# A change to a kernel

A Trainium2 kernel in raw Bass. Each change is traced through the code before it is run; then its result is given, and at the end why.

## The inputs

From the reference program:

~~~python
kernel_name = 'mk_perceiver_d1_seqx_r4_77a807'
~~~

The reference program's inputs, by name, type and shape:

~~~text
x: float32 [64, 32, 256]
ctx_768: float32 [64, 257, 192]
mask_1x1xSxS2_bk0: bool [1, 1, 32, 257]
L0_xattn_ln_gamma: float32 [256]
L0_xattn_ln_beta: float32 [256]
L0_xattn_Wq: float32 [256, 1024]
L0_xattn_Wkv: float32 [192, 2048]
L0_xattn_Wo: float32 [1024, 256]
L0_xattn_bo: float32 [256]
L0_attn_ln_gamma: float32 [256]
L0_attn_ln_beta: float32 [256]
L0_attn_W_qkv: float32 [256, 768]
L0_attn_b_qkv: float32 [768]
L0_attn_W_proj: float32 [256, 256]
L0_attn_b_proj: float32 [256]
L0_ffn_W_r: float32 [256, 256]
L0_ffn_W_k: float32 [256, 256]
L0_ffn_W_v: float32 [256, 256]
L0_ffn_mu_r: float32 [256]
L0_ffn_mu_k: float32 [256]
~~~

## The kernel

This version passes the check below. Parts that the changes do not touch are left out, as marked.

~~~python
from contextlib import ExitStack
import concourse.bass as bass
from concourse import mybir
ALU = mybir.AluOpType
ACT = mybir.ActivationFunctionType
AX = mybir.AxisListType
F32 = mybir.dt.float32
F32R = mybir.dt.float32r
I32 = mybir.dt.int32
U8 = mybir.dt.uint8
P = 128
NB, NQ, DM = 64, 32, 256
NK, DC = 257, 192
NKF = 256
NH, DH = 16, 64
SH, SD = 16, 16
GB = 8
NG = NB // GB
TOK = GB * NQ
XT_TILES = TOK // P
HT = 4
NT = NH // HT
NPAIR = NH // 2
NCTX = 4
EPS = 1e-5
BIG = 3.0e38
MASKED = 1.0e30
# ... lines 28 to 50 stand in the diff
    with ExitStack() as es:
        def sb(name, shape, dt=F32):
# ... lines 53 to 69 left out
        G1, B1, G2, B2, MUR, MUK, MUR1, MUK1 = range(8)
# ... lines 71 to 77 left out
        headm = sb("headm", [P, 8])
# ... lines 79 to 81 left out
        left_h = sb("left_h", [P, 2, NB], F32R)
        left_l = sb("left_l", [P, 2, NB], F32R)
        leftr = sb("leftr", [P, 2, 16, GB])
        cx_in = [sb(f"cx_in{r}", [P, 2, 256]) for r in range(NCTX)]
        cT_h = [sb(f"cT_h{r}", [P, 2, NK + 1], F32R) for r in range(2)]
        cT_l = [sb(f"cT_l{r}", [P, 2, NK + 1], F32R) for r in range(2)]
# ... lines 88 to 95 left out
        prT = sb("prT", [P, 2, NH * NQ])
# ... lines 97 to 101 left out
        xn = sb("xn", [P, 2, DM])
# ... lines 103 to 105 left out
        x1 = sb("x1", [P, 2, DM])
        x2 = x1
        hn = sb("hn", [P, 2, DM])
        hT = sb("hT", [P, 2, TOK])
        q2T = sb("q2T", [P, 2, TOK])
        kT2 = hn
        kM = sb("kM", [P, 2, 8, P])
# ... lines 113 to 121 left out
        st = sb("st", [P, 3, 2, 6])
        mv = sb("mv", [P, 3, 2, 2])
        lw = sb("lw", [P, 3, 4, 2])
        li = sb("li", [P, 3, 2], I32)
        stage = acm[:].rearrange("p h t -> p (h t)")
# ... lines 127 to 136 left out
        probT, ac_main, ac_tail, aux, pre, post = (psum(n) for n in ("probT", "ac_main", "ac_tail", "aux", "pre", "post"))
# ... lines 138 to 143 left out
        x_in, xres_in, stored = sem("x_in"), sem("xres_in"), sem("stored")
        ctx_loaded = [sem(f"ctx_loaded{r}") for r in range(NCTX)]
        left_ready, col_ready = sem("left_ready"), sem("col_ready")
        aux_full, aux_free = sem("aux_full"), sem("aux_free")
        pre_full, pre_free = sem("pre_full"), sem("pre_free")
        post_full, post_free = sem("post_full"), sem("post_free")
        qk_full, qk_upper, qk_split, ctx_upper, kM_ready = (sem(n) for n in ("qk_full", "qk_upper", "qk_split", "ctx_upper", "kM_ready"))
        scores_done, scores_masked, exp_done = sem("scores_done"), sem("scores_masked"), sem("exp_done")
        recip_done, probs_ready, lastp_ready = sem("recip_done"), sem("probs_ready"), sem("lastp_ready")
        probT_full, probT_copied = sem("probT_full"), sem("probT_copied")
        ac_done, acm_copied, act_copied = sem("ac_done"), sem("acm_copied"), sem("act_copied")
        ln_link = [sem(f"ln_link{n}") for n in range(3)]
        ln_ready = [sem(f"ln_ready{n}") for n in range(3)]
# ... lines 157 to 165 left out
        def after(eng, s, value):
            if isinstance(value, int) and value <= 0:
                return
            eng.wait_ge(s, value)
        def alone(eng):
            eng.sem_inc(waits_passed)
        def nth(jobs, name, g):
            return g * len(jobs) + jobs.index(name) + 1
        def groups(eng, group):
            group(0, True, False)
            group(1, True, True)
# ... lines 177 to 190 stand in the diff
        N_WEIGHTS, N_STAGED, N_SMALL, N_SETUP, N_ZEROED = 7, 7, 9, 9, 5
        @block.sync
        def _(sp):
            def load_ctx(b, slot):
                rows = ctx_in[bass.ds(b, 1), 0:NKF, :].rearrange("o (k p) c -> p (o k) c", p=P)
# ... lines 196 to 199 left out
            sp.dma_start(xn[:], token_rows(x_rows, 0)).then_inc(x_in, 16)
            sp.dma_start(wk_main, Wkv[0:P, 0:NH * DH]).then_inc(staged_in, 16)
            sp.dma_start(wk_tail, Wkv[P:DC, 0:NH * DH]).then_inc(staged_in, 16)
            sp.dma_start(left_in[:, 0:DC], ctx_in[:, NKF, :]).then_inc(staged_in, 16)
            sp.dma_start(left_in[:, DC:256], ctx_in[:, NKF, P:DC]).then_inc(staged_in, 16)
# ... lines 205 to 245 left out
            sp.wait_ge(stored, 16 * NG)
        @block.gpsimd
        def _(pool):
# ... lines 249 to 255 left out
            for r in range(2):
                pool.memset(cT_h[r][:, :, NK].bitcast(F32), 0.0)
                last = pool.memset(cT_l[r][:, :, NK].bitcast(F32), 0.0)
# ... lines 259 to 269 stand in the diff
                for t in (2 * half, 2 * half + 1):
                    p = pr[j % 2][:, t, :]
                    last = pool.tensor_scalar(p, p, rsum[:, j % 2, t:t + 1], poison[:, 0:1], ALU.mult, ALU.mult)
                last.then_inc(probs_ready, 1)
                if half == 1:
                    if j == 0:
                        after(pool, aux_full, g * len(AUX))
                    pool.wait_ge(probs_ready, 2 * (g * GB + j) + 2)
                    alone(pool)
                    pool.tensor_copy(lastp[:, :, j], pr[j % 2][:, :, NKF]).then_inc(lastp_ready, 1)
            def job(name, g):
                if name == "XB":
                    pool.wait_ge(xres_in, 16 * (g + 1))
# ... lines 283 to 302 stand in the diff
            def group(g, has_pre, has_post):
# ... lines 304 to 330 stand in the diff
            pe.wait_ge(staged_in, 16 * N_STAGED)
            pe.transpose(banks[0][:, 0:NB], left_in[:, 0:P], ident[0:NB, 0:NB])
# ... lines 333 to 354 left out
            def pre_job(name, g):
                after(pe, pre_free, nth(PRE, name, g) - 1)
                if name == "XT":
                    after(pe, qk_split, g * len(QK))
                if name == "XT":
                    pe.wait_ge(ln_ready[0], g + 1)
                    last = transposes(pre, xn)
                else:
                    n = int(name[1])
                    for i in range(2):
                        for k in range(2):
                            last = pe.matmul(pre[:, i * TOK:(i + 1) * TOK], wq[:, k, (2 * n + i) * P:(2 * n + i + 1) * P],
                                             xnT[:, k, :], start=(k == 0), stop=(k == 1))
                last.then_inc(pre_full, 1)
# ... lines 369 to 417 left out
            def prob_transposes(g, j, half):
                n = 2 * (g * GB + j) + half
                pe.wait_ge(probs_ready, n + 1)
                after(pe, probT_copied, n)
                for m in range(2):
                    for i in range(2):
                        last = pe.transpose(probT[:, m * 256 + i * P:m * 256 + (i + 1) * P],
                                            pr[j % 2][:, 2 * half + i, m * P:(m + 1) * P], ident[:])
                last.then_inc(probT_full, 1)
            def weigh(g, j):
                pe.wait_ge(probT_copied, 2 * (g * GB + j) + 2)
                after(pe, acm_copied, g * GB + j)
                after(pe, act_copied, g * GB + j)
                c = cx_in[j % NCTX]
                for m in range(2):
                    pe.matmul(ac_main[:], c[:, m, 0:P], prT[:, m, :], start=(m == 0), stop=(m == 1))
                    by_pair = prT[:, m, :].rearrange("p (n r q) -> p n r q", r=2, q=NQ)
                    for r in range(2):
                        last = pe.matmul(ac_tail[r * 64:r * 64 + 64, 0:TOK], c[:, m, P:DC], by_pair[:, :, r, :],
                                         start=(m == 0), stop=(m == 1))
                last.then_inc(ac_done, 1)
            def post_job(name, g):
                if name not in POST:
# ... lines 441 to 447 stand in the diff
                        pe.wait_ge(acm_copied, (g + 1) * GB)
                        pe.wait_ge(act_copied, (g + 1) * GB)
                        pe.wait_ge(aux_free, (g + 1) * len(AUX))
                    for i in range(2):
                        p, half = 2 * n + i, slice(i * TOK, (i + 1) * TOK)
                        for r in range(2):
                            pe.matmul(post[r * 64:r * 64 + 64, half], wvn[:, (2 * p + r) * DH:(2 * p + r + 1) * DH],
# ... lines 455 to 521 left out
                elif name == "FV":
                    pe.wait_ge(ka_ready, g + 1)
                    for a in range(2):
                        for k in range(2):
# ... lines 526 to 567 stand in the diff
        @block.scalar
        def _(act):
            act.wait_ge(setup_full, 1)
            act.activation(left[:].rearrange("p k b -> p (k b)"), banks[0][:, 0:2 * NB], ACT.Copy)
            act.activation(left_h[:].rearrange("p k b -> p (k b)"), banks[0][:, 0:2 * NB], ACT.Copy).then_inc(left_upper, 1)
            for n, w in enumerate((wrT, wkT, wvT)):
                act.wait_ge(setup_full, 6 + n)
                act.activation(w[:].rearrange("p k d -> p (k d)"), banks[5 + n][:], ACT.Copy).then_inc(setup_copied, 1)
            act.wait_ge(small_in, 16 * N_SMALL)
            def pre_job(name, g):
                act.wait_ge(pre_full, nth(PRE, name, g))
                if name == "XT":
                    for k in range(2):
                        last = act.activation(xnT[:, k, :], pre[:, k * TOK:(k + 1) * TOK], ACT.Identity,
                                              bias=cols[:, B1, k:k + 1], scale=cols[:, G1, k:k + 1])
                else:
                    n = int(name[1])
                    last = act.activation(qT[:, 2 * n:2 * n + 2, :].rearrange("p n t -> p (n t)"), pre[:], ACT.Copy)
                last.then_inc(pre_free, 1)
            def qk_copy(n, g):
                act.wait_ge(qk_full, g * len(QK) + n + 1)
                kind, p = QK[n]
                src = qk_bank[n % 3][:].rearrange("p (i b q) -> p b i q", i=2, q=NQ)
                if kind == "main":
                    dst = qk_h[:, :, 2 * p * NQ:(2 * p + 2) * NQ].rearrange("p b (i q) -> p b i q", q=NQ)
                    act.activation(dst, src, ACT.Copy).then_inc(qk_upper, 1)
                else:
                    for r in range(2):
                        rows = slice(r * 64, r * 64 + 64)
# ... lines 597 to 606 stand in the diff
                    after(act, probT_full, 2 * (g * GB + j - 1))
# ... lines 608 to 630 stand in the diff
                if name[:2] == "OT":
                    n = int(name[2])
                    last = act.activation(qT[:, 2 * n:2 * n + 2, :].rearrange("p n t -> p (n t)"), post[:], ACT.Copy)
                elif name == "T2":
                    for k in range(2):
                        last = act.activation(hT[:, k, :], post[:, k * TOK:(k + 1) * TOK], ACT.Identity,
                                              bias=cols[:, B2, k:k + 1], scale=cols[:, G2, k:k + 1])
# ... lines 638 to 647 left out
                elif name == "T4":
                    for k in range(2):
                        last = act.activation(cvT[:, k, :], post[:, k * TOK:(k + 1) * TOK], ACT.Identity, bias=bcol[:, 4 + k:5 + k])
                elif name == "T3":
                    last = act.activation(x3T[:, :, :, 1:NQ + 1], post[:].rearrange("p (k b q) -> p k b q", k=2, q=NQ), ACT.Copy)
                elif name == "FK":
# ... lines 654 to 689 stand in the diff
        @block.vector
        def _(dve):
            dve.wait_ge(ident_made, 2)
            dve.tensor_reduce(headm[:], ident[:].rearrange("p (h d) -> p h d", d=16), AX.X, ALU.add).then_inc(consts_made, 1)
            dve.tensor_reduce(seqm[:], ident[0:NQ, 0:NQ].rearrange("p (t b) -> p b t", b=GB), AX.X, ALU.add).then_inc(consts_made, 1)
            dve.tensor_reduce(leftm[:], ident[:].rearrange("p (r t b) -> p t r b", r=4, b=GB), AX.X, ALU.add).then_inc(consts_made, 1)
            dve.wait_ge(mask_in, 64)
            dve.tensor_reduce(poison[:, 1:2], mraw[:], AX.X, ALU.max).then_inc(consts_made, 1)
            dve.tensor_scalar(mbias[:], mraw[:], -MASKED, MASKED, ALU.mult, ALU.add).then_inc(consts_made, 1)
# ... lines 699 to 701 left out
            dve.tensor_tensor(poison[:, 0:1], poison[:, 0:1], poison[:, 1:2], ALU.mult).then_inc(setup_copied, 1)
            dve.wait_ge(left_upper, 1)
            dve.tensor_tensor(left_l[:].rearrange("p k b -> p (k b)"), banks[0][:, 0:2 * NB],
                              left_h[:].rearrange("p k b -> p (k b)"), ALU.subtract).then_inc(setup_copied, 1)
            dve.wait_ge(zeroed, 2)
            for n in range(4):
                dve.wait_ge(setup_full, 2 + n)
                src = banks[1 + n][:, 0:2 * DC].rearrange("p (i c) -> p i c", i=2)
                for r in range(2):
                    half = slice(r * 64, r * 64 + 64)
                    dst = nwk[half].rearrange("p (n r) c -> p n r c", r=2)[:, 2 * n:2 * n + 2, r, :]
# ... lines 713 to 745 stand in the diff
                src = qk_bank[n % 3][:].rearrange("p (i b q) -> p b i q", i=2, q=NQ)
                if kind == "main":
                    upper, dst = (t[:, :, 2 * p * NQ:(2 * p + 2) * NQ].rearrange("p b (i q) -> p b i q", q=NQ) for t in (qk_h, qk_l))
                    dve.tensor_tensor(dst, src, upper, ALU.subtract).then_inc(qk_split, 1)
                else:
                    heads = qk_t[:, :, 2 * p * NQ:(2 * p + 4) * NQ].rearrange("p b (i r q) -> p b i r q", r=2, q=NQ)
                    for r in range(2):
# ... lines 753 to 762 stand in the diff
                after(dve, exp_done, n - 1)
                alone(dve)
                dve.tensor_tensor_reduce(sm[:, t % 2, :], score[t % 2][:, 0:NK], mbias[:], DH ** -0.5, BIG,
                                         ALU.add, ALU.min, nmx[:, j % 2, t:t + 1]).then_inc(scores_masked, 1)
            def reciprocals(g, j, half):
# ... lines 768 to 777 stand in the diff
                                ac_tail[:, 0:TOK].rearrange("p (n q) -> p n q", q=NQ)).then_inc(act_copied, 1)
            def aux_job(name, g):
                if name[:2] == "LV":
                    n = int(name[2])
                    dve.wait_ge(aux_full, nth(AUX, name, g))
                    keep = leftm[:, 2 * n:2 * n + 2].rearrange("p t r -> p (t r)").unsqueeze(2).broadcast_to([P, 8, DH])
                    dve.tensor_tensor(lv[:, 8 * n:8 * n + 8, :], aux[:].rearrange("p (h d) -> p h d", d=DH), keep,
                                      ALU.mult).then_inc(aux_free, 1)
                elif name == "LT":
                    dve.wait_ge(aux_full, nth(AUX, name, g))
                    for r in range(4):
                        own = aux[0:NQ, r * NQ:(r + 1) * NQ].unsqueeze(1).broadcast_to([NQ, GB, NQ])
                        last = dve.tensor_tensor(spread[r * NQ:(r + 1) * NQ], own,
# ... lines 791 to 797 stand in the diff
                elif name in ("WO0", "WO1"):
                    a = int(name[2])
                    dve.wait_ge(post_full, nth(POST, name, g))
# ... lines 801 to 818 stand in the diff
                    rows = post[:].rearrange("p (h k) -> p h k", k=NQ)
                    dve.tensor_reduce(smx[:, a, :], rows, AX.X, ALU.max).then_inc(smx_ready, 1)
                    dve.wait_ge(smx_ready, 2 * g + a + 1)
                    dve.tensor_tensor(sc[:, a], rows, smx[:, a, :].unsqueeze(2).broadcast_to([P, SH, NQ]),
                                      ALU.subtract).then_inc(post_free, 1)
                elif name[:2] == "SM":
                    a = int(name[2])
                    dve.wait_ge(sexp_done, 2 * g + a + 1)
                    dve.tensor_reduce(ssm[:, a, :], sc[:, a], AX.X, ALU.add).then_inc(ssum_done, 1)
# ... lines 828 to 831 left out
                elif name == "VR":
                    dve.wait_ge(post_full, nth(POST, name, g))
# ... lines 834 to 837 left out
                    last.then_inc(post_free, 1)
                elif name == "PJ":
                    dve.wait_ge(post_full, nth(POST, name, g))
# ... lines 841 to 855 stand in the diff
                            last = dve.scalar_tensor_tensor(out=mix[:, 2 * s + k, :].rearrange("p (b q) -> p b q", q=NQ),
                                                            in0=x3T[:, k, :, 1:NQ + 1], scalar=cols[:, mu, k:k + 1],
                                                            in1=mixt[:, 2 * s + k, :].rearrange("p (b q) -> p b q", q=NQ),
                                                            op0=ALU.mult, op1=ALU.add)
                    last.then_inc(mixed, 1)
                elif name == "FR":
                    dve.wait_ge(post_full, nth(POST, name, g))
                    after(dve, y_ready, g)
                    dve.tensor_scalar(er.rearrange("p a c -> p (a c)"), post[:], EXP_MAX, None, ALU.max).then_inc(post_free, 1)
                elif name == "SG":
                    dve.wait_ge(er_exp, g + 1)
                    dve.tensor_scalar(er, er, 1.0, None, ALU.add).then_inc(er_one, 1)
                    dve.wait_ge(er_one, g + 1)
                    dve.reciprocal(er, er).then_inc(r_ready, 1)
                elif name == "FV":
                    dve.wait_ge(post_full, nth(POST, name, g))
# ... lines 872 to 924 stand in the diff
_OUTS = [((NB, NQ, DM), "float32")]
def kernel(**inputs):
# ... lines 927 to 932 left out
    for name in _INS:
        a = _np.ascontiguousarray(inputs[name])
        arrays[f"in_{name}_dram"] = a
        args.append(nc.dram_tensor(f"in_{name}_dram", a.shape, _mybir.dt.from_np(a.dtype), kind="ExternalInput").ap())
    for i, (shape, dtype) in enumerate(_OUTS):
        dt = _mybir.dt.from_np(_np.dtype(dtype))
        args.append(nc.dram_tensor(f"out_{i}_dram", shape, dt, kind="ExternalOutput").ap())
# ... lines 940 to 942 left out
~~~

## The check

Each version is built for the chip and then run in the instruction-level simulator with its race detector on. The run must end, and the outputs must be finite and agree with the reference within bounds. A version can fail by a data race, a semaphore race, a deadlock, NaN or inf, wrong values, a read of memory that it has not written, or a refusal by the build. The simulator fills memory that was never written with NaN and refuses most reads of bytes that still belong to an earlier tile.

## Change 1, to the kernel above

~~~diff
--- before.py
+++ after.py
@@ -28,23 +28,30 @@
 EXP_MAX = -87.0
 RSQRT_SEED = float(0x5F3759DF)
 NEWTON = 3
-AUX = [f"CT{j}" for j in range(GB)] + ["LV0", "LV1", "LT"]
 QK = [job for p in range(0, NPAIR, 2) for job in (("main", p), ("main", p + 1), ("tail", p))]
-PRE = ["XT", "Q0", "Q1", "Q2", "Q3"]
-POST = ["OT0", "OT1", "OT2", "OT3", "WO0", "WO1", "T2", "QT", "KT", "VR", "SC0", "SC1",
-        "PT0", "PT1", "PV", "T4", "PJ", "T3", "FR", "FK", "FV"]
-GAPS = [
-    [["XB", "OT0"], [], ["OT1"], [], ["OT2"], [], ["OT3"], []],
-    [["WO0"], [], [], ["WO1"], [], ["LN1"], [], []],
-    [["T2"], [], ["XT"], [], ["QT"], ["Q0"], [], ["KT"]],
-    [["KM0"], ["VR"], [], ["SC0"], ["Q1", "KM1"], [], ["SC1"], ["SM0"]],
-    [["SM1"], ["Q2"], [], ["PT0"], [], ["PT1"], [], ["PV"]],
-    [[], ["Q3"], ["T4"], [], ["PJ"], [], [], []],
-    [["T3"], ["MIX"], [], [], ["FR"], ["LV0"], ["FK"], []],
-    [["LV1"], ["SG"], [], ["FV"], [], [], [], []],
+STEPS = [
+    "CT XB OT0 S0 A0 R1 N1 P0 OT1 S1 A1 S2 R0 OT2 P1 A2 N0 S3 OT3 A3 AC A4".split(),
+    "CT WO0 S0 R1 N1 P0 S1 WO1 S2 R0 P1 B0 N0 S3 B1 AC B2".split(),
+    "CT B3 B4 S0 R1 T2 N1 P0 XT S1 S2 R0 QT P1 N0 X1 Q0 S3 AC KT".split(),
+    "CT KM0 S0 R1 VR N1 P0 KM1 S1 SC0 S2 E0 R0 Q1 P1 KM2 N0 S3 KM3 SC1 AC SM0 E1 W0".split(),
+    "CT SM1 W1 S0 R1 Q2 N1 P0 S1 PT0 S2 R0 P1 PT1 N0 S3 AC PV".split(),
+    "CT S0 R1 Q3 N1 P0 T4 S1 S2 R0 PJ P1 C0 N0 S3 C1 AC C2".split(),
+    "CT C3 C4 T3 S0 R1 M0 N1 P0 M1 S1 S2 R0 FR P1 LV0 N0 EZ S3 FK KA AC".split(),
+    "LV1 S0 R1 SG N1 P0 S1 FV YO S2 R0 P1 N0 S3 AC".split(),
+    "R1 N1 K0 P0 K1 K2 P1 K3 K4 K5 AC K6 LT K7 CT K8 K9 K10 K11".split(),
 ]
-TILE_AT = {1: 0, 3: 1, 4: 2, 6: 3}
-HALF_AT = {2: 0, 5: 1}
+FLOW = [name for step in STEPS for name in step]
+AUX = ["CT0"]
+for j, step in enumerate(STEPS[:GB]):
+    AUX += [f"CT{j + 1}" if name == "CT" else name for name in step if name in ("CT", "LV0", "LV1")]
+AUX.append("LT")
+PRE = [name for name in FLOW if name in ("XT", "Q0", "Q1", "Q2", "Q3")]
+POST = [name for name in FLOW if name in (
+    "OT0", "OT1", "OT2", "OT3", "WO0", "WO1", "T2", "QT", "KT", "VR", "SC0", "SC1", "PT0", "PT1", "PV", "T4",
+    "PJ", "T3", "FR", "FK", "FV")]
+FOR_PRE = PRE + ["A0", "A1", "A2", "A3", "A4"] + [f"K{n}" for n in range(len(QK))]
+CORE = ("CT", "S0", "S1", "S2", "S3", "R0", "R1", "N0", "N1", "P0", "P1", "AC", "LV0", "LV1", "LT")
+ON_DVE = ("OT1", "OT3", "P0")
 LN_LINKS = 5 + 3 * NEWTON
 def perceiver_layer(nc, x, ctx_in, mask, g1, be1, Wq, Wkv, Wo, bo, g2, be2, Wqkv, bqkv, Wproj, bproj,
                     Wr, Wk, Wv, mur, muk, out):
@@ -177,14 +184,24 @@
             with eng.Fori(2, NG - 1) as g:
                 group(g, True, True)
             group(NG - 1, False, True)
-        def jobs_at(j, piece, has_pre, has_post):
-            for name in GAPS[j][piece]:
-                if name in PRE or name == "LN1":
-                    if has_pre:
-                        yield name
-                elif name in AUX:
-                    yield name
-                elif has_post:
+        def group_jobs(g, has_pre, has_post):
+            for j, step in enumerate(STEPS):
+                for name in step:
+                    if name in CORE:
+                        if not (j == 0 and name in ("R1", "N1", "P0", "P1", "AC")) and not (j == GB and name == "CT" and not has_pre):
+                            yield j, name, g
+                    elif name in FOR_PRE:
+                        if has_pre:
+                            yield j, name, g + 1
+                    elif has_post:
+                        yield j, name, g - 1
+        def next_sequence(g, j):
+            return g * GB + j + 1 if j < GB else (g + 1) * GB
+        def next_context(g, j):
+            return (f"CT{j + 1}", g) if j < GB - 1 else ("CT0", g + 1)
+        def closing_jobs():
+            for name in FLOW:
+                if name not in CORE and name not in FOR_PRE:
                     yield name
         es.enter_context(nc.allow_non_contiguous_dma(reason="per-channel vectors, one element to a partition"))
         block = es.enter_context(nc.Block())
@@ -259,11 +276,12 @@
             last.then_inc(zeroed, 1)
             pool.memset(vb[:], 0.0).then_inc(zeroed, 1)
             pool.memset(x3T[:, :, :, 0], 0.0).then_inc(zeroed, 1)
-            def columns(g, j):
-                after(pool, scores_done, g * GB * NT + (j - 1) * NT)
+            def columns(b, name):
+                after(pool, scores_done, (b - 1) * NT)
                 alone(pool)
-                pool.tensor_copy(cT_h[j % 2][:, :, NKF], left_h[:, :, bass.ds(g * GB + j, 1)].rearrange("p k o -> p (k o)"))
-                pool.tensor_copy(cT_l[j % 2][:, :, NKF], left_l[:, :, bass.ds(g * GB + j, 1)].rearrange("p k o -> p (k o)")).then_inc(col_ready, 1)
+                r = int(name[2]) % 2
+                pool.tensor_copy(cT_h[r][:, :, NKF], left_h[:, :, bass.ds(b, 1)].rearrange("p k o -> p (k o)"))
+                pool.tensor_copy(cT_l[r][:, :, NKF], left_l[:, :, bass.ds(b, 1)].rearrange("p k o -> p (k o)")).then_inc(col_ready, 1)
             def normalise(g, j, half):
                 pool.wait_ge(recip_done, 2 * (g * GB + j) + half + 1)
                 alone(pool)
@@ -283,20 +301,20 @@
                     for a in range(2):
                         last = pool.tensor_tensor(xb[:, a, :], xb[:, a, :], bo_row[:], ALU.add)
                     last.then_inc(xb_ready, 1)
-                elif name == "T2":
+                elif name == "X1":
                     pool.wait_ge(post_free, nth(POST, "WO1", g))
                     for a in range(2):
                         last = pool.tensor_tensor(xb[:, a, :], x1[:, a, :], bp_row[:], ALU.add)
                     last.then_inc(x1b_ready, 1)
-                elif name in ("SM0", "SM1"):
-                    a = int(name[2])
+                elif name in ("W0", "W1"):
+                    a = int(name[1])
                     pool.wait_ge(srecip_done, 2 * g + a + 1)
                     pool.tensor_tensor(sc[:, a], sc[:, a], rs2[:, a, :].unsqueeze(2).broadcast_to([P, SH, NQ]),
                                        ALU.mult).then_inc(p2_ready, 1)
-                elif name == "FK":
+                elif name == "KA":
                     pool.wait_ge(post_free, nth(POST, "FK", g))
                     pool.tensor_tensor(ka, kr, kr, ALU.mult).then_inc(ka_ready, 1)
-                elif name == "FV":
+                elif name == "YO":
                     pool.wait_ge(post_free, nth(POST, "FV", g))
                     after(pool, stored, 16 * g)
                     pool.tensor_tensor(yo[:], er, x2[:], ALU.add).then_inc(y_ready, 1)
@@ -304,27 +322,21 @@
                 after(pool, aux_full, g * len(AUX))
                 alone(pool)
                 pool.tensor_copy(leftr[:], left[:, :, bass.ds(g * GB, GB)].unsqueeze(2).broadcast_to([P, 2, 16, GB])).then_inc(left_ready, 1)
-                columns(g, 0)
-                for j in range(GB):
-                    for piece in range(8):
-                        if piece == 0 and j < GB - 1:
-                            columns(g, j + 1)
-                        if piece == 2 and j > 0:
-                            normalise(g, j - 1, 1)
-                        if piece == 5:
-                            normalise(g, j, 0)
-                        for name in jobs_at(j, piece, has_pre, has_post):
-                            job(name, g - 1)
-                normalise(g, GB - 1, 1)
+                for j, name, own in group_jobs(g, has_pre, has_post):
+                    if name == "CT":
+                        columns(next_sequence(g, j), next_context(g, j)[0])
+                    elif name in ("N0", "N1"):
+                        half = int(name[1])
+                        normalise(g, j - half, half)
+                    else:
+                        job(name, own)
             pool.wait_ge(setup_copied, N_SETUP)
             pool.wait_ge(consts_made, 7)
             pool.wait_ge(weights_in, 16 * N_WEIGHTS)
+            columns(0, "CT0")
             groups(pool, group)
-            for j in range(GB):
-                for piece in range(8):
-                    for name in jobs_at(j, piece, False, True):
-                        if name not in AUX:
-                            job(name, NG - 1)
+            for name in closing_jobs():
+                job(name, NG - 1)
         @block.tensor
         def _(pe):
             pe.wait_ge(ident_made, 2)
@@ -441,7 +453,7 @@
                     return
                 after(pe, post_free, nth(POST, name, g) - 1)
                 if name[:2] == "SC":
-                    pe.wait_ge(kM_ready, 2 * g + int(name[2]) + 1)
+                    pe.wait_ge(kM_ready, 4 * g + 2 * int(name[2]) + 2)
                 if name[:2] == "OT":
                     n = int(name[2])
                     if n == 0:
@@ -526,42 +538,29 @@
                             last = pe.matmul(post[:, a * DM:(a + 1) * DM], ka[:, k, a * P:(a + 1) * P], wvT[:, k, :],
                                              start=(k == 0), stop=(k == 1))
                 last.then_inc(post_full, 1)
-            def job(name, g):
-                if name in PRE:
-                    pre_job(name, g + 1)
-                elif name in AUX:
-                    aux_job(name, g)
-                else:
-                    post_job(name, g - 1)
             def group(g, has_pre, has_post):
-                aux_job("CT0", g)
-                for j in range(GB):
-                    for piece in range(8):
-                        if piece == 0 and j < GB - 1:
-                            aux_job(f"CT{j + 1}", g)
-                        elif piece in TILE_AT:
-                            scores(g, j, TILE_AT[piece])
-                        elif piece in HALF_AT and j > 0:
-                            prob_transposes(g, j - 1, HALF_AT[piece])
-                        elif piece == 7 and j > 0:
-                            weigh(g, j - 1)
-                        for name in jobs_at(j, piece, has_pre, has_post):
-                            job(name, g)
-                for n in range(len(QK)):
-                    if n == 1:
-                        prob_transposes(g, GB - 1, 0)
-                    if n == 3:
-                        prob_transposes(g, GB - 1, 1)
-                    if n == 6:
-                        weigh(g, GB - 1)
-                    if n == 7:
-                        aux_job("LT", g)
-                    if has_pre:
-                        qk_job(n, g + 1)
+                for j, name, own in group_jobs(g, has_pre, has_post):
+                    if name == "CT":
+                        aux_job(*next_context(g, j))
+                    elif name in ("LV0", "LV1", "LT"):
+                        aux_job(name, g)
+                    elif name in ("S0", "S1", "S2", "S3"):
+                        scores(g, j, int(name[1]))
+                    elif name in ("P0", "P1"):
+                        prob_transposes(g, j - 1, int(name[1]))
+                    elif name == "AC":
+                        weigh(g, j - 1)
+                    elif name in PRE:
+                        pre_job(name, own)
+                    elif name[0] == "K" and name in FOR_PRE:
+                        qk_job(int(name[1:]), own)
+                    else:
+                        post_job(name, own)
             for name in PRE:
                 pre_job(name, 0)
             for n in range(len(QK)):
                 qk_job(n, 0)
+            aux_job("CT0", 0)
             groups(pe, group)
             for name in POST:
                 post_job(name, NG - 1)
@@ -597,10 +596,11 @@
                         dst = qk_t[rows, :, 2 * p * NQ:(2 * p + 4) * NQ].rearrange("p b (i r q) -> p b i r q", r=2, q=NQ)[:, :, :, r]
                         last = act.activation(dst, src[rows], ACT.Copy)
                     last.then_inc(qk_upper, 1)
-            def context(g, j):
-                act.wait_ge(aux_full, nth(AUX, f"CT{j}", g))
-                after(act, scores_done, g * GB * NT + (j - 1) * NT)
-                act.activation(cT_h[j % 2][:, :, 0:NKF], aux[:].rearrange("p (k m) -> p k m", k=2), ACT.Copy).then_inc(ctx_upper, 1)
+            def context(b, name, g):
+                act.wait_ge(aux_full, nth(AUX, name, g))
+                after(act, scores_done, (b - 1) * NT)
+                r = int(name[2]) % 2
+                act.activation(cT_h[r][:, :, 0:NKF], aux[:].rearrange("p (k m) -> p k m", k=2), ACT.Copy).then_inc(ctx_upper, 1)
             def exponent(g, j, t):
                 act.wait_ge(scores_masked, g * GB * NT + j * NT + t + 1)
                 if t == 0:
@@ -608,23 +608,26 @@
                     after(act, lastp_ready, g * GB + j - 1)
                 act.activation(pr[j % 2][:, t, :], sm[:, t % 2, :], ACT.Exp, bias=nmx[:, j % 2, t:t + 1], scale=-1.0,
                                accum_out=ssum[:, j % 2, t:t + 1]).then_inc(exp_done, 1)
-            def prob_copy(g, j):
-                act.wait_ge(probT_full, 2 * (g * GB + j) + 2)
-                act.activation(prT[:, :, 256:512], probT[:].rearrange("p (m c) -> p m c", m=2), ACT.Copy).then_inc(probT_copied, 1)
+            def prob_copy(g, j, half):
+                act.wait_ge(probT_full, 2 * (g * GB + j) + half + 1)
+                if half == 0:
+                    after(act, ac_done, g * GB + j)
+                act.activation(prT[:, :, half * 256:(half + 1) * 256], probT[:].rearrange("p (m c) -> p m c", m=2),
+                               ACT.Copy).then_inc(probT_copied, 1)
             def weighed(g, j):
                 act.wait_ge(ac_done, g * GB + j + 1)
                 act.activation(acm[:, :, j * NQ:(j + 1) * NQ], ac_main[:].rearrange("p (h q) -> p h q", q=NQ),
                                ACT.Copy).then_inc(acm_copied, 1)
             def post_job(name, g):
-                if name not in ("OT0", "OT2", "T2", "QT", "KT", "SC0", "SC1", "PT0", "PT1", "PV", "T4", "T3", "FK", "FR"):
+                if name in ON_DVE or name not in ("OT0", "OT1", "OT2", "OT3", "T2", "QT", "KT", "E0", "E1", "PT0", "PT1", "PV", "T4", "T3", "FK", "EZ"):
                     return
-                if name[:2] == "SC":
-                    a = int(name[2])
-                    act.wait_ge(post_free, nth(POST, name, g))
+                if name in ("E0", "E1"):
+                    a = int(name[1])
+                    act.wait_ge(post_free, nth(POST, f"SC{a}", g))
                     act.activation(sc[:, a], sc[:, a], ACT.Exp, scale=float(SD) ** -0.5).then_inc(sexp_done, 1)
                     return
-                if name == "FR":
-                    act.wait_ge(post_free, nth(POST, name, g))
+                if name == "EZ":
+                    act.wait_ge(post_free, nth(POST, "FR", g))
                     act.activation(er, er, ACT.Exp, scale=-1.0).then_inc(er_exp, 1)
                     return
                 act.wait_ge(post_full, nth(POST, name, g))
@@ -654,36 +657,28 @@
                     after(act, ka_ready, g)
                     last = act.activation(kr.rearrange("p k t -> p (k t)"), post[:], ACT.Relu)
                 last.then_inc(post_free, 1)
-            def job(name, g):
-                if name in PRE:
-                    pre_job(name, g + 1)
-                elif name not in AUX:
-                    post_job(name, g - 1)
             def group(g, has_pre, has_post):
-                context(g, 0)
-                for j in range(GB):
-                    for piece in range(8):
-                        if piece == 0 and j < GB - 1:
-                            context(g, j + 1)
-                        elif piece in TILE_AT:
-                            exponent(g, j, TILE_AT[piece])
-                        elif piece == 5 and j > 0:
-                            prob_copy(g, j - 1)
-                        elif piece == 7 and j > 0:
-                            weighed(g, j - 1)
-                        for name in jobs_at(j, piece, has_pre, has_post):
-                            job(name, g)
-                for n in range(len(QK)):
-                    if n == 3:
-                        prob_copy(g, GB - 1)
-                    if n == 6:
-                        weighed(g, GB - 1)
-                    if has_pre:
-                        qk_copy(n, g + 1)
+                for j, name, own in group_jobs(g, has_pre, has_post):
+                    if name == "CT":
+                        context(next_sequence(g, j), *next_context(g, j))
+                    elif name in ("S0", "S1", "S2", "S3"):
+                        exponent(g, j, int(name[1]))
+                    elif name in ("P0", "P1"):
+                        if name not in ON_DVE:
+                            prob_copy(g, j - 1, int(name[1]))
+                    elif name == "AC":
+                        weighed(g, j - 1)
+                    elif name in PRE:
+                        pre_job(name, own)
+                    elif name[0] == "K" and name in FOR_PRE:
+                        qk_copy(int(name[1:]), own)
+                    elif name not in CORE:
+                        post_job(name, own)
             for name in PRE:
                 pre_job(name, 0)
             for n in range(len(QK)):
                 qk_copy(n, 0)
+            context(0, "CT0", 0)
             groups(act, group)
             for name in POST:
                 post_job(name, NG - 1)
@@ -713,33 +708,42 @@
                     dve.tensor_scalar(dst, src[half, :, 0:P], -1.0, None, ALU.mult)
                     last = dve.tensor_scalar(nwkt[half, 2 * n:2 * n + 2, r * 64:r * 64 + 64], src[half, :, P:DC], -1.0, None, ALU.mult)
                 last.then_inc(setup_copied, 1)
-            def layer_norm(n, g, src, dst, scale, shift):
-                links = [0]
-                def link(ins):
-                    links[0] += 1
-                    ins.then_inc(ln_link[n], 1)
-                    dve.wait_ge(ln_link[n], g * LN_LINKS + links[0])
+            def layer_norm(n, stage, g, src, dst, scale, shift):
+                def linked(i):
+                    dve.wait_ge(ln_link[n], g * LN_LINKS + i)
                 w, y, q = lw[:, n, 0, :], lw[:, n, 1, :], lw[:, n, 2, :]
-                dve.bn_stats(st[:, n, 0, :], src[:, 0, :])
-                link(dve.bn_stats(st[:, n, 1, :], src[:, 1, :]))
-                alone(dve)
-                dve.bn_aggr(mv[:, n, 0, :], st[:, n, 0, :])
-                link(dve.bn_aggr(mv[:, n, 1, :], st[:, n, 1, :]))
-                link(dve.tensor_scalar(w, mv[:, n, :, 1], scale, shift, ALU.mult, ALU.add))
-                link(dve.tensor_scalar(li[:, n, :], w.bitcast(I32), 1, None, ALU.logical_shift_right))
-                link(dve.tensor_scalar(y.bitcast(I32), li[:, n, :], -1.0, RSQRT_SEED, ALU.mult, ALU.add))
-                for _ in range(NEWTON):
-                    link(dve.tensor_tensor(q, y, y, ALU.mult))
-                    link(dve.scalar_tensor_tensor(out=q, in0=q, scalar=-0.5, in1=w, op0=ALU.mult, op1=ALU.mult))
-                    link(dve.scalar_tensor_tensor(out=y, in0=q, scalar=1.5, in1=y, op0=ALU.add, op1=ALU.mult))
-                assert links[0] == LN_LINKS
-                for a in range(2):
-                    last = dve.tensor_scalar(dst[:, a, :], src[:, a, :], mv[:, n, a, 0:1], y[:, a:a + 1],
-                                             ALU.subtract, ALU.mult)
-                last.then_inc(ln_ready[n], 1)
-            def norm_input(g):
-                dve.wait_ge(x_in, 16 * (g + 1))
-                layer_norm(0, g, xn, xn, 1.0 + EPS, EPS * EPS)
+                if stage == 0:
+                    dve.bn_stats(st[:, n, 0, :], src[:, 0, :])
+                    dve.bn_stats(st[:, n, 1, :], src[:, 1, :]).then_inc(ln_link[n], 1)
+                    linked(1)
+                    alone(dve)
+                    dve.bn_aggr(mv[:, n, 0, :], st[:, n, 0, :])
+                    dve.bn_aggr(mv[:, n, 1, :], st[:, n, 1, :]).then_inc(ln_link[n], 1)
+                elif stage < 4:
+                    if stage == 1:
+                        linked(2)
+                        dve.tensor_scalar(w, mv[:, n, :, 1], scale, shift, ALU.mult, ALU.add).then_inc(ln_link[n], 1)
+                        linked(3)
+                        dve.tensor_scalar(li[:, n, :], w.bitcast(I32), 1, None, ALU.logical_shift_right).then_inc(ln_link[n], 1)
+                        linked(4)
+                        dve.tensor_scalar(y.bitcast(I32), li[:, n, :], -1.0, RSQRT_SEED, ALU.mult, ALU.add).then_inc(ln_link[n], 1)
+                    i = 5 + 3 * (stage - 1)
+                    linked(i)
+                    dve.tensor_tensor(q, y, y, ALU.mult).then_inc(ln_link[n], 1)
+                    linked(i + 1)
+                    dve.scalar_tensor_tensor(out=q, in0=q, scalar=-0.5, in1=w, op0=ALU.mult, op1=ALU.mult).then_inc(ln_link[n], 1)
+                    linked(i + 2)
+                    dve.scalar_tensor_tensor(out=y, in0=q, scalar=1.5, in1=y, op0=ALU.add, op1=ALU.mult).then_inc(ln_link[n], 1)
+                else:
+                    linked(LN_LINKS)
+                    for a in range(2):
+                        last = dve.tensor_scalar(dst[:, a, :], src[:, a, :], mv[:, n, a, 0:1], y[:, a:a + 1],
+                                                 ALU.subtract, ALU.mult)
+                    last.then_inc(ln_ready[n], 1)
+            def norm_input(stage, g):
+                if stage == 0:
+                    dve.wait_ge(x_in, 16 * (g + 1))
+                layer_norm(0, stage, g, xn, xn, 1.0 + EPS, EPS * EPS)
             def qk_lower(n, g):
                 dve.wait_ge(qk_upper, g * len(QK) + n + 1)
                 kind, p = QK[n]
@@ -753,10 +757,11 @@
                         own, other = slice(r * 64, r * 64 + 64), slice(64 - r * 64, 128 - r * 64)
                         last = dve.tensor_tensor(heads[other, :, :, r], src[own], heads[own, :, :, r], ALU.subtract)
                     last.then_inc(qk_split, 1)
-            def ctx_lower(g, j):
-                dve.wait_ge(ctx_upper, g * GB + j + 1)
-                dve.tensor_tensor(cT_l[j % 2][:, :, 0:NKF], aux[:].rearrange("p (k m) -> p k m", k=2),
-                                  cT_h[j % 2][:, :, 0:NKF], ALU.subtract).then_inc(aux_free, 1)
+            def ctx_lower(b, name, g):
+                dve.wait_ge(ctx_upper, b + 1)
+                r = int(name[2]) % 2
+                dve.tensor_tensor(cT_l[r][:, :, 0:NKF], aux[:].rearrange("p (k m) -> p k m", k=2),
+                                  cT_h[r][:, :, 0:NKF], ALU.subtract).then_inc(aux_free, 1)
             def mask_scores(g, j, t):
                 n = g * GB * NT + j * NT + t
                 dve.wait_ge(scores_done, n + 1)
@@ -768,10 +773,11 @@
                 dve.wait_ge(exp_done, g * GB * NT + j * NT + 2 * half + 2)
                 s = slice(2 * half, 2 * half + 2)
                 dve.reciprocal(rsum[:, j % 2, s], ssum[:, j % 2, s]).then_inc(recip_done, 1)
-            def prob_copy(g, j):
-                dve.wait_ge(probT_full, 2 * (g * GB + j) + 1)
-                after(dve, ac_done, g * GB + j)
-                dve.tensor_copy(prT[:, :, 0:256], probT[:].rearrange("p (m c) -> p m c", m=2)).then_inc(probT_copied, 1)
+            def prob_copy(g, j, half):
+                dve.wait_ge(probT_full, 2 * (g * GB + j) + half + 1)
+                if half == 0:
+                    after(dve, ac_done, g * GB + j)
+                dve.tensor_copy(prT[:, :, half * 256:(half + 1) * 256], probT[:].rearrange("p (m c) -> p m c", m=2)).then_inc(probT_copied, 1)
             def weighed(g, j):
                 dve.wait_ge(ac_done, g * GB + j + 1)
                 dve.tensor_copy(act_[:, :, j * NQ:(j + 1) * NQ],
@@ -791,7 +797,7 @@
                                                  seqm[:].unsqueeze(2).broadcast_to([NQ, GB, NQ]), ALU.mult)
                     last.then_inc(aux_free, 1)
             def post_job(name, g):
-                if name in ("OT1", "OT3"):
+                if name[:2] == "OT" and name in ON_DVE:
                     n = int(name[2])
                     dve.wait_ge(post_full, nth(POST, name, g))
                     dve.tensor_copy(qT[:, 2 * n:2 * n + 2, :].rearrange("p n t -> p (n t)"), post[:]).then_inc(post_free, 1)
@@ -801,18 +807,18 @@
                     dve.wait_ge(xb_ready, g + 1)
                     after(dve, y_ready, g)
                     dve.tensor_tensor(x1[:, a, :], post[:, 0:DM], xb[:, a, :], ALU.add).then_inc(post_free, 1)
-                    if a == 1:
-                        dve.wait_ge(post_free, nth(POST, name, g))
-                        layer_norm(1, g, x1, hn, 1.0 + EPS, EPS * EPS)
+                elif name[0] == "B":
+                    if name == "B0":
+                        dve.wait_ge(post_free, nth(POST, "WO1", g))
+                    layer_norm(1, int(name[1]), g, x1, hn, 1.0 + EPS, EPS * EPS)
                 elif name[:2] == "KM":
-                    a = int(name[2])
-                    dve.wait_ge(post_free, nth(POST, "KT", g))
-                    if a == 1:
+                    a, c = divmod(int(name[2]), 2)
+                    if name == "KM0":
+                        dve.wait_ge(post_free, nth(POST, "KT", g))
+                    if name == "KM2":
                         dve.wait_ge(post_full, nth(POST, "SC0", g))
-                    for c in range(2):
-                        last = dve.tensor_tensor(kM[:, c], kT2[:, c, a * P:(a + 1) * P].unsqueeze(1).broadcast_to([P, 8, P]),
-                                                 headm[:].unsqueeze(2).broadcast_to([P, 8, P]), ALU.mult)
-                    last.then_inc(kM_ready, 1)
+                    dve.tensor_tensor(kM[:, c], kT2[:, c, a * P:(a + 1) * P].unsqueeze(1).broadcast_to([P, 8, P]),
+                                      headm[:].unsqueeze(2).broadcast_to([P, 8, P]), ALU.mult).then_inc(kM_ready, 1)
                 elif name[:2] == "SC":
                     a = int(name[2])
                     dve.wait_ge(post_full, nth(POST, name, g))
@@ -841,15 +847,18 @@
                     dve.wait_ge(x1b_ready, g + 1)
                     dve.tensor_tensor(x2[:].rearrange("p a c -> p (a c)"), post[:], xb[:].rearrange("p a c -> p (a c)"),
                                       ALU.add).then_inc(post_free, 1)
-                    dve.wait_ge(post_free, nth(POST, name, g))
-                    layer_norm(2, g, x2, hn, 1.0, EPS)
-                elif name == "MIX":
+                elif name[0] == "C":
+                    if name == "C0":
+                        dve.wait_ge(post_free, nth(POST, "PJ", g))
+                    layer_norm(2, int(name[1]), g, x2, hn, 1.0, EPS)
+                elif name == "M0":
                     dve.wait_ge(post_free, nth(POST, "T3", g))
                     for s, (mu, mu1) in enumerate(((MUR, MUR1), (MUK, MUK1))):
                         for k in range(2):
                             last = dve.tensor_scalar(mixt[:, 2 * s + k, :].rearrange("p (b q) -> p b q", q=NQ),
                                                      x3T[:, k, :, 0:NQ], cols[:, mu1, k:k + 1], None, ALU.mult)
                     last.then_inc(half_mixed, 1)
+                elif name == "M1":
                     dve.wait_ge(half_mixed, g + 1)
                     for s, (mu, mu1) in enumerate(((MUR, MUR1), (MUK, MUK1))):
                         for k in range(2):
@@ -872,53 +881,40 @@
                     dve.wait_ge(r_ready, g + 1)
                     dve.tensor_tensor(er.rearrange("p a c -> p (a c)"), post[:], er.rearrange("p a c -> p (a c)"),
                                       ALU.mult).then_inc(post_free, 1)
-            def job(name, g):
-                if name == "LN1":
-                    norm_input(g + 1)
-                elif name in AUX:
-                    aux_job(name, g)
-                elif name not in PRE:
-                    post_job(name, g - 1)
             def group(g, has_pre, has_post):
-                ctx_lower(g, 0)
-                for j in range(GB):
-                    for piece in range(8):
-                        if piece == 0 and j < GB - 1:
-                            ctx_lower(g, j + 1)
-                        if piece in TILE_AT:
-                            mask_scores(g, j, TILE_AT[piece])
-                        elif piece == 2 and j > 0:
-                            prob_copy(g, j - 1)
-                        elif piece == 7 and j > 0:
-                            weighed(g, j - 1)
-                        if piece == 1 and j > 0:
-                            reciprocals(g, j - 1, 1)
-                        if piece == 4:
-                            reciprocals(g, j, 0)
-                        for name in jobs_at(j, piece, has_pre, has_post):
-                            job(name, g)
-                reciprocals(g, GB - 1, 1)
-                for n in range(len(QK)):
-                    if n == 1:
-                        prob_copy(g, GB - 1)
-                    if n == 6:
-                        weighed(g, GB - 1)
-                    if n == 7:
-                        aux_job("LT", g)
-                    if has_pre:
-                        qk_lower(n, g + 1)
+                for j, name, own in group_jobs(g, has_pre, has_post):
+                    if name == "CT":
+                        ctx_lower(next_sequence(g, j), *next_context(g, j))
+                    elif name in ("S0", "S1", "S2", "S3"):
+                        mask_scores(g, j, int(name[1]))
+                    elif name in ("R0", "R1"):
+                        half = int(name[1])
+                        reciprocals(g, j - half, half)
+                    elif name in ("P0", "P1"):
+                        if name in ON_DVE:
+                            prob_copy(g, j - 1, int(name[1]))
+                    elif name == "AC":
+                        weighed(g, j - 1)
+                    elif name in ("LV0", "LV1", "LT"):
+                        aux_job(name, g)
+                    elif name in FOR_PRE:
+                        if name[0] == "A":
+                            norm_input(int(name[1]), own)
+                        elif name[0] == "K":
+                            qk_lower(int(name[1:]), own)
+                    elif name not in CORE:
+                        post_job(name, own)
             dve.wait_ge(small_in, 16 * N_SMALL)
             dve.tensor_scalar(cols[:, MUR1:MUK1 + 1, :], cols[:, MUR:MUK + 1, :], -1.0, 1.0, ALU.mult, ALU.add).then_inc(consts_made, 1)
             dve.wait_ge(consts_made, 7)
-            norm_input(0)
+            for stage in range(5):
+                norm_input(stage, 0)
             for n in range(len(QK)):
                 qk_lower(n, 0)
+            ctx_lower(0, "CT0", 0)
             groups(dve, group)
-            for j in range(GB):
-                for piece in range(8):
-                    for name in jobs_at(j, piece, False, True):
-                        if name not in AUX:
-                            post_job(name, NG - 1)
+            for name in closing_jobs():
+                post_job(name, NG - 1)
 _INS = ["x", "ctx_768", "mask_1x1xSxS2_bk0", "L0_xattn_ln_gamma", "L0_xattn_ln_beta", "L0_xattn_Wq", "L0_xattn_Wkv",
         "L0_xattn_Wo", "L0_xattn_bo", "L0_attn_ln_gamma", "L0_attn_ln_beta", "L0_attn_W_qkv", "L0_attn_b_qkv",
         "L0_attn_W_proj", "L0_attn_b_proj", "L0_ffn_W_r", "L0_ffn_W_k", "L0_ffn_W_v", "L0_ffn_mu_r", "L0_ffn_mu_k"]
~~~

### Trace

1. The diff, hunk by hunk.
 - Constants: `GAPS`, `TILE_AT` and `HALF_AT` give way to `STEPS`. `FLOW`, `AUX`, `PRE` and `POST` are derived from it, and `FOR_PRE`, `CORE` and `ON_DVE` are new.
 - `group_jobs`, `next_sequence`, `next_context` and `closing_jobs` replace `jobs_at`.
 - Pool: `columns(b, name)`; `T2`, `SM0/1`, `FK`, `FV` become `X1`, `W0/1`, `KA`, `YO`; the closing uses `closing_jobs()`.
 - PE: `SC` waits for `kM_ready` at `4 * g + 2 * a + 2`; dispatch goes through `group_jobs`; CT0 of the next group moves between K7 and K8.
 - ACT: `context`, `prob_copy` with a half, and exponent jobs renamed to `E0`, `E1` and `EZ`.
 - DVE: staged `layer_norm`; `prob_copy` with a half; `KM0..3`; `B0..4`, `C0..4`, `M0/M1`; the closing uses `closing_jobs()`.

2. Do the derived lists match the old ones? `AUX` starts with CT0. Steps 0 to 6 each hold one CT, giving CT1 to CT7, with LV0 after CT7 in step 6. LV1 comes from step 7, then LT is appended, for 11 entries. Filtering `FLOW` for `POST` gives OT0..3, WO0, WO1, T2, QT, KT, VR, SC0, SC1, PT0, PT1, PV, T4, PJ, T3, FR, FK, FV. That is the old order of 21 names, so `nth` keeps its values. `POST` holds no E0, E1 or EZ. `PRE` is XT, Q0..Q3 as before.

3. Is the moved CT0 numbered correctly? In step 8 the PE runs `K6 LT K7 CT`, and `next_context(g, 8)` is `("CT0", g + 1)`, so `nth` gives (g+1)*11+1, right after LT's g*11+11. `next_sequence` gives (g+1)*8. The first CT0 is issued before `groups` on PE, ACT, DVE and Pool. The last group skips step 8's CT through `name == "CT" and not has_pre`. The AUX counts are consistent.

4. Do the halves of one sequence stay in order? At step j, S0..S3 belong to j, while P0, P1, R1, N1 and AC belong to j-1. R0 and N0 use `j - half` with half 0, so j. Step 0 skips R1, N1, P0, P1 and AC; step 8 handles sequence 7. DVE copies P0 after `after(dve, ac_done, g * GB + j)`. ACT copies P1 on `probT_full` 2n+2, which the PE raises only after `probT_copied` 2n+1 from DVE. The two writes of `prT` are therefore both behind the previous weigh.

5. Layer-norm link counts: stage 0 raises 1 and 2. Stage 1 raises 3, 4, 5 and then 6, 7, 8 with i = 5. Stage 2 uses i = 8 and raises 9..11; stage 3 uses i = 11 and raises 12..14. Stage 4 waits for `LN_LINKS` = 5 + 9 = 14. Each read has a wait for its writer, and `lw[:, n]` and `mv[:, n]` are separate for each norm, so interleaving A, B and C does not mix them.

6. kM: each of KM0..KM3 adds 1, so a group adds 4. SC0 waits for 4g+2 and SC1 for 4g+4. KM2 waits for `post_full` of SC0 before overwriting `kM[:, 0]`; KM3 follows behind that same wait on DVE. The bytes SC0 reads are protected.

7. Dispatch of stray names: on PE, A0 or R0 falls to `post_job`, which starts `if name not in POST:` and returns. On Pool, S0 and similar names match no branch of `job`. On ACT, the core names are excluded before `post_job`. K0..K11 are picked by `name in FOR_PRE`, so KT, KA and KM do not leak into the QK code.

8. The ACT renames. Formerly the softmax exponent ran under names SC0 and SC1, and the receptance exponent under FR; all are in `POST`. Now the branch is `if name in ("E0", "E1"):` with `.then_inc(sexp_done, 1)`, and `if name == "EZ":` with `.then_inc(er_exp, 1)`. SC0, SC1 and FR are absent from the accepted tuple, so they return at once. Inside `group`, `group_jobs` yields E0 and E1 in step 3 and EZ in step 6, with own = g-1, when `has_post`. Group 1 does it for 0, a middle group 4 for 3, and group 7 for 6.

9. Who does it for group NG-1 = 7? Pool and DVE close with `for name in closing_jobs():`, which walks `FLOW`. ACT keeps the unchanged lines `for name in POST:` / `post_job(name, NG - 1)`. By step 2, `POST` contains none of E0, E1, EZ. Could SC0 still trigger the exponent there? No: step 8's first test returns. ACT's closing therefore runs OT0, OT2, T2, QT, KT, PT0 and the rest, but no exponent.

10. The counts: `sexp_done` gains two for each of groups 0..6, ending at 14. DVE's closing reaches SM0 and executes `dve.wait_ge(sexp_done, 2 * g + a + 1)` = 2*7+0+1 = 15. The only printed increment is the E0/E1 branch, so 15 is never reached. DVE stops there. `srecip_done`, which Pool's W0 waits for, and the rest of the softmax for group 7 stay behind it. Pool's YO for group 7 is never reached, so the output cannot be complete. EZ would fail the same way: `dve.wait_ge(er_exp, g + 1)` wants 8 and only 7 arrive.

11. Could DVE get stuck earlier, or another fault come first? A0 moves to step 0 and waits for `x_in` 16*(g+2) in that group. The SP loop that feeds it is left out, so no finding rests on it. X1 still waits for `post_free` of WO1, KA for FK, YO for FV, and M1 waits on `half_mixed` after M0. W0 and W1 come after SM0 and SM1 in `FLOW` and run on a different engine, so nothing circular appears.

12. Weighing: the AUX, probability, layer-norm and kM rearrangements close on the printed lines. The closing on ACT does not: E0, E1 and EZ of the last group are dropped on every schedule, and DVE waits for 15 on a semaphore that ends at 14. The forecast is a hang in the tail after the last group.

Verdict before the run: it deadlocks (chance of passing: 3 in 100).

### Result

The version deadlocked.

~~~text
DeadlockException: Deadlock detected!
simulate(): machine quiescent with 28 timeline(s) still parked — deadlock:
  core 0 I-1025: parked on SemWait { wait: SyncWait { sync_type: semaphore, id: 153, ant_name: Some("srecip_done"), wait_mode: sem_ge_imm, wait_value: Some(15), wait_reg: None }, receive_overhead_ns: 35 }
  core 0 I-308: parked on SemWait { wait: SyncWait { sync_type: semaphore, id: 161, ant_name: Some("y_ready"), wait_mode: sem_ge_imm, wait_value: Some(8), wait_reg: None }, receive_overhead_ns: 0 }
  core 0 I-4187: parked on SemWait { wait: SyncWait { sync_type: semaphore, id: 154, ant_name: Some("p2_ready"), wait_mode: sem_ge_imm, wait_value: Some(15), wait_reg: None }, receive_overhead_ns: 29 }
  core 0 I-5319: parked on SemWait { wait: SyncWait { sync_type: semaphore, id: 124, ant_name: Some("post_full"), wait_mode: sem_ge_imm, wait_value: Some(160), wait_reg: None }, receive_overhead_ns: 8 }
[cut]
~~~

## Trying a fix

Steps 9 and 10 found it. For g = 7, Pool's W0 waits for `srecip_done` 15, `PT0` for `p2_ready` 15, likely ACT for `post_full` 7*21+13 = 160, and likely SP for `y_ready` 8. The `sexp_done` wait lies in the cut part. ACT's closing must walk `closing_jobs()`.

~~~diff
--- before.py
+++ after.py
@@ -681,5 +681,5 @@
             context(0, "CT0", 0)
             groups(act, group)
-            for name in POST:
+            for name in closing_jobs():
                 post_job(name, NG - 1)
         @block.vector
~~~

ACT now runs E0, E1 and EZ for group 7, so `sexp_done` reaches 16 and `er_exp` reaches 8. Names foreign to ACT return at its first test, and the order is that of the groups, so no new cycle appears. The PE closing holds every PE job in `POST` already. The remaining risk is a fault in the tail that the hang hid, or one in left-out lines such as the SP loop. Chance of passing: 92 in 100.

The patched version passed the check.

The pass confirms in the simulator that the missing increments were the fault and that no second fault lay behind them; the patched version was not run on a chip. The patch cures it, adds no wait beyond those that E0, E1 and EZ carry themselves, and gives up nothing of the change. PE's closing loop over `POST` needs no mend. The try marks as likely its assignments of waits to ACT and SP; the SP loop is a left-out part. The PE line by which `PT0` waits for `p2_ready` is left out too, so that assignment is inferred from the semaphore's name and the value 15.

## Why change 1 failed

The deciding rule comes from the code: each awaited value needs an issued increment, in the tail as in the groups. Before change 1, the exponents ran under `SC0`, `SC1` and `FR`. Those names stand in `POST`, so the same ACT closing loop issued them for the last group.

A chip would hang too: the Trainium skill's page "Debugging Trainium Hangs" names unsatisfiable semaphore waits as a cause.

The trace in hindsight. Steps 8 to 10 decided it, and the first run ended in the tail as they forecast.

Step 9 is too broad for the failing run where it says that the closing "runs OT0, OT2, T2, QT, KT, PT0 and the rest". PE cannot issue PT0 before W0 of group 7 is done, so ACT's wait for PT0 never passes and nothing after it runs.

Step 10's second dropped job, EZ, is real but was not reached in that run; the patched version issues it through the same loop. The moved `x_in` wait, left open in step 11 because the SP loop is not printed, is settled for the simulator by the pass of the patched version.

To carry over. When jobs are renamed or split in a schedule shared by several engines, check each engine's prologue and closing loop too: every job of that engine whose increment is still awaited there must be in the list that its loop walks or be issued there by a direct call, as CT0 is in the prologue here, and the last group's count must reach its waits.
